# Group normalization, 3x3 convolution with bias, and residual add

A Trainium2 kernel in raw Bass, and a series of changes to it. Each change is traced through the code, then its result is given.

Eight images sit in SBUF as four pairs of 128-partition tiles, one partition per channel and row/column parity. ScalarE and VectorE sum squares and values, the tensor engine averages them over each group through `avg`, and ScalarE writes the normalized 33 by 33 quarter into one of two `gs` buffers. Four matmuls per 11-row chunk form the convolution in one of two PSUM tensors; VectorE adds it and the bias back into the image in place, while GpSimd adds the bias to the remaining rows and columns. The helper `put` records semaphore counts as tokens, emits a wait only for counts an engine has not yet learned, and `emit_loop` folds the tensor engine's stream after the prologue into a loop of four rounds. DMAs load from the sync and ScalarE queues, finished tiles are stored from the sync queue, and a closing assertion and `sem_clear` end the kernel.

## The reference

~~~python
import numpy as np
import jax
import jax.numpy as jnp
def _softmax(x, axis=-1):
    return jax.nn.softmax(x, axis=axis)
def _gelu(x):
    return jax.nn.gelu(x, approximate=True)
def _silu(x):
    return jax.nn.silu(x)
def _sigmoid(x):
    return jax.nn.sigmoid(x)
def _layernorm(x, axis=-1, eps=1e-5):
    m = jnp.mean(x, axis=axis, keepdims=True)
    v = jnp.var(x, axis=axis, keepdims=True)
    return (x - m) / jnp.sqrt(v + eps)
def _scatter_add(tgt, idx, src, axis=0):
    return tgt.at[idx].add(src)
def _segment_sum(src, seg, n):
    return jax.ops.segment_sum(src, seg, n)
kernel_name = 'mk_conv_preact_d1_conv_nchw32_a35970'
def setup_inputs(seed: int = 0):
    np.random.seed(seed)
    _w = jnp.asarray
    def _rec_inputs():
        import jax
        import jax.numpy as jnp
        _gk = jax.random.key(seed)
        x = -0.0002928 + 1 * jax.random.normal(jax.random.fold_in(_gk, 1), (8, 32, 128, 128), jnp.float32)
        return x
    x = _rec_inputs()
    def _L0_conv_setup():
        import jax, jax.numpy as jnp
        import numpy as np
        key = jax.random.key(seed)
        k1, k2, k3 = jax.random.split(key, 3)
        x = jax.random.normal(k1, (8, 32, 128, 128), dtype=jnp.float32)
        weight = jax.random.normal(k2, (32, 32, 3, 3), dtype=jnp.float32)
        bias = jax.random.normal(k3, (32,), dtype=jnp.float32)
        return {'x': x, 'weight': weight, 'bias': bias, 'stride': 1, 'padding': 1}
    _L0_conv_all = _L0_conv_setup()
    _L0_conv_in = {k: v for k, v in _L0_conv_all.items() if k in ('weight', 'bias', )}
    del _L0_conv_all
    return {
        "x": x,
        "L0_conv_weight": _L0_conv_in["weight"],
        "L0_conv_bias": _L0_conv_in["bias"],
    }
def reference(x, L0_conv_weight, L0_conv_bias):
    import jax
    import jax.numpy as jnp
    def _L0_conv_ref(x, weight, bias, stride, padding):
        import jax, jax.numpy as jnp
        import numpy as np
        B, C, H, W = x.shape
        O, _, K, _ = weight.shape
        fft_H = 2 ** int(np.ceil(np.log2(H + K - 1)))
        fft_W = 2 ** int(np.ceil(np.log2(W + K - 1)))
        px = jnp.pad(x, ((0, 0), (0, 0), (0, fft_H - H), (0, fft_W - W)))
        fx = jnp.fft.fft2(px, norm='ortho')
        pw = jnp.pad(weight, ((0, 0), (0, 0), (0, fft_H - K), (0, fft_W - K)))
        wf = jnp.fft.fft2(pw, norm='ortho')
        fout = jnp.einsum('bihw,oihw->bohw', fx, wf)
        sp = jnp.fft.ifft2(fout, norm='ortho').real
        out_h = (H + 2 * padding - K) // stride + 1
        out_w = (W + 2 * padding - K) // stride + 1
        sh = (fft_H - out_h) // 2
        sw = (fft_W - out_w) // 2
        out = sp[:, :, sh:sh + out_h, sw:sw + out_w]
        return out + bias[None, :, None, None]
    def _gn(v, G=16, eps=1e-5):
        B_, C_, H_, W_ = v.shape
        g = v.reshape(B_, G, C_ // G, H_, W_)
        m = jnp.mean(g, axis=(2, 3, 4), keepdims=True)
        s = jnp.var(g, axis=(2, 3, 4), keepdims=True)
        return ((g - m) / jnp.sqrt(s + eps)).reshape(v.shape)
    def _ln_c(v, eps=1e-6):
        m = jnp.mean(v, axis=1, keepdims=True)
        s = jnp.var(v, axis=1, keepdims=True)
        return (v - m) / jnp.sqrt(s + eps)
    def _ln_t(v, eps=1e-5):
        m = jnp.mean(v, axis=-1, keepdims=True)
        s = jnp.var(v, axis=-1, keepdims=True)
        return (v - m) / jnp.sqrt(s + eps)
    def _to_tokens(v):
        B_, C_, H_, W_ = v.shape
        return v.reshape(B_, C_, H_ * W_).transpose(0, 2, 1)
    def _from_tokens(t, like):
        B_, C_, H_, W_ = like.shape
        return t.transpose(0, 2, 1).reshape(B_, C_, H_, W_)
    x = x + _L0_conv_ref(_gn(x), L0_conv_weight, L0_conv_bias, 1, 1)
    return x
~~~

## The kernel

This version passes the check below.

~~~python
import concourse.bass as bass
from concourse import mybir
F32 = mybir.dt.float32
AF = mybir.ActivationFunctionType
ALU = mybir.AluOpType
P = 128
EPS = 1e-5
FFT = 256
FILL = 8
BANK = 512
LANDED = 16
class Queues:
    def __init__(self, nc):
        self.nc = nc
        self.names = {"pe": nc.tensor, "dve": nc.vector, "act": nc.scalar, "pool": nc.gpsimd, "sp": nc.sync}
        self.sems = {}
        self.done = {}
        self.seen = {name: {} for name in self.names}
        self.kept = None
        for name in self.names:
            if name != "sp":
                self.sems[name] = nc.alloc_semaphore(f"done_{name}")
                self.done[name] = 0
    def semaphore(self, name):
        self.sems[name] = self.nc.alloc_semaphore(name)
        self.done[name] = 0
    def _learn(self, name, token):
        for of, value in token.items():
            self.seen[name][of] = max(self.seen[name].get(of, 0), value)
    def __call__(self, name, emit, *needs, mark=False, adds=None):
        engine, seen = self.names[name], self.seen[name]
        if name == "pe" and self.kept is not None:
            self.kept.append((emit, [(of, token[of]) for token, of in needs if seen.get(of, 0) < token[of]], mark))
            for token, of in needs:
                self._learn(name, token)
            if not mark:
                return None
            self.done[name] += 1
            return {**seen, name: self.done[name]}, name
        waits = {}
        for token, of in needs:
            if seen.get(of, 0) < token[of]:
                waits[of] = max(waits.get(of, 0), token[of])
        for token, of in needs:
            self._learn(name, token)
        waits = list(waits.items())
        for of, value in waits[:-1]:
            engine.wait_ge(self.sems[of], value)
        op = emit(engine)
        if waits:
            of, value = waits[-1]
            op.wait_op(self.sems[of], value, "sem-ge")
        if adds is not None:
            of, by = adds, LANDED
        elif mark:
            of, by = name, int(mark)
        else:
            return None
        op.then_inc(self.sems[of], by)
        self.done[of] += by
        return {**seen, of: self.done[of]}, of
    @staticmethod
    def ahead(token, by):
        token, of = token
        return {**token, of: token[of] - by}, of
    def emit_loop(self, times, steps):
        kept, self.kept = self.kept, None
        size = len(kept) // times
        assert size * times == len(kept)
        rounds = [kept[k * size : (k + 1) * size] for k in range(times)]
        seen, plan = {}, []
        for place in range(size):
            waits = {}
            for k in range(times):
                assert rounds[k][place][2] == rounds[0][place][2]
                for of, value in rounds[k][place][1]:
                    value -= k * steps[of]
                    if value > seen.get(of, 0):
                        seen[of] = waits[of] = value
            plan.append(waits)
        for waits in plan:
            for of, value in waits.items():
                assert 0 < value and value + (times - 1) * steps[of] <= self.done[of], (of, value)
        engine = self.names["pe"]
        values, at = {}, {}
        for of in steps:
            first = next(plan[place][of] for place in range(size) if of in plan[place])
            values[of] = engine.alloc_register(f"value_{of}")
            at[of] = first
            engine.reg_mov(values[of], at[of])
        begin = dict(at)
        with engine.Fori(0, times):
            for place in range(size):
                emit, _, mark = rounds[0][place]
                for of, value in plan[place].items():
                    if value != at[of]:
                        engine.reg_add(values[of], values[of], value - at[of])
                        at[of] = value
                    engine.wait_ge(self.sems[of], values[of])
                op = emit(engine)
                if mark:
                    op.then_inc(self.sems["pe"], 1)
            for of in steps:
                engine.reg_add(values[of], values[of], begin[of] + steps[of] - at[of])
def conv_preact_kernel(nc: bass.Bass, x: bass.AP, wb: bass.AP, out: bass.AP):
    NPAIR, _, _, H, W = x.shape
    B = 2 * NPAIR
    C = P // 4
    LO = (FFT - 2 * H) // 4 - 1
    N = H - LO
    ROWS = 11
    NCHUNK = N // ROWS
    def sbuf(name, *shape):
        return nc.alloc_sbuf_tensor(name, list(shape), F32).ap()
    def psum(name, *shape):
        return nc.alloc_psum_tensor(name, list(shape), F32).ap()
    put = Queues(nc)
    pairs = [sbuf(f"x{pair}", P, 2, H, W) for pair in range(NPAIR)]
    xts = [pairs[img // 2][:, img % 2] for img in range(B)]
    wb_sb = sbuf("wb_sb", *wb.shape)
    loaded = {}
    def load(to, of, *needs, by="sp"):
        name = f"load{len(put.sems)}"
        put.semaphore(name)
        return put(by, lambda e: e.dma_start(to, of), *needs, adds=name)
    weights_in = load(wb_sb, wb, by="act")
    eps = sbuf("eps", P, 1)
    eps_ok = put("pool", lambda e: e.memset(eps, EPS * FFT * FFT), mark=True)
    loaded[0] = []
    for half in range(2):
        rows = slice(half * H // 2, (half + 1) * H // 2)
        loaded[0].append((rows.stop, load(xts[0][:, rows, :], x[0, :, 0, rows, :], eps_ok)))
    for img in range(1, 4):
        loaded[img] = [(H, load(xts[img], x[img // 2, :, img % 2]))]
    for pair in range(2, NPAIR):
        loaded[2 * pair] = loaded[2 * pair + 1] = [(H, load(pairs[pair], x[pair]))]
    def rows_in(img, last):
        return [token for k, (_, token) in enumerate(loaded[img]) if k == 0 or loaded[img][k - 1][0] < last]
    NUMBERS = 8 * H * W
    pair = sbuf("pair", P, P // 2, 2)
    w_sb = sbuf("w_sb", P, 4 * P)
    half = sbuf("half", P, 2 * C)
    avg = sbuf("avg", P, P)
    warm = sbuf("warm", P, 1)
    idle = sbuf("idle", P, 1)
    bias_sb = sbuf("bias_sb", P, 1)
    pair_ok = put("pool", lambda e: e.memset(pair, 1.0 / NUMBERS), mark=True)
    for step, base in ((-1, 0), (1, 1)):
        pair_ok = put(
            "pool",
            lambda e: e.affine_select(
                out=pair, in_=pair, pattern=[[2 * step, P // 2], [0, 2]], base=base,
                channel_multiplier=-step, compare_op=ALU.is_ge, fill=0.0,
            ),
            pair_ok, mark=True,
        )
    pair2 = pair.rearrange("p a b -> p (a b)")
    pair_ok = put(
        "pool", lambda e: e.tensor_add(half, pair2[:, 0 : 2 * C], pair2[:, 2 * C : 4 * C]), pair_ok, mark=True
    )
    avg_ok = put(
        "pool",
        lambda e: e.tensor_add(
            avg.rearrange("p (q c) -> p q c", q=4), *(
                half[:, k * C : (k + 1) * C].unsqueeze(1).to_broadcast([P, 4, C]) for k in range(2)
            )
        ),
        pair_ok, mark=True,
    )
    put("act", lambda e: e.activation(warm, eps, AF.Sqrt), eps_ok)
    gs = [sbuf(f"g{k}", P, N, N) for k in range(2)]
    first_sums = sbuf("first_sums", P, 2, 2)
    sums = [sbuf(f"sums{k}", P, 3) for k in range(2)]
    unused = sbuf("unused", P, H * W)
    origins = [sbuf(f"origin{img}", P, 1) for img in range(B)]
    squares = [sbuf(f"square{img}", P, 1) for img in range(B)]
    variances = [sbuf(f"var{img}", P, 1) for img in range(B)]
    stds = [sbuf(f"std{img}", P, 1) for img in range(B)]
    rstds = [sbuf(f"rstd{img}", P, 2) for img in range(B)]
    pss = [psum(f"ps{k}", P, NCHUNK, BANK) for k in range(2)]
    ps_ms = psum("ps_m", P, BANK)
    ps_w = psum("ps_w", P, BANK)
    first_ok, pilot_ok, origin_ok, sums_ok, group_ok, means_read = {}, {}, {}, {}, {}, {}
    normal, conv_ok, biased, added = {}, {}, {}, {}
    def take_first(img, *needs):
        first_ok[img] = put(
            "pool", lambda e: e.tensor_copy(sums[(img - 1) % 2][:, 2:3], xts[img][:, 0, 0:1]),
            *rows_in(img, 1), *needs, *([group_ok[img - 3]] if img > 3 else []), mark=True,
        )
    def pilot(img):
        pilot_ok[img] = put(
            "pe", lambda e: e.matmul(ps_w[:, img : img + 1], avg, xts[img][:, 0, 0:1], start=True, stop=True),
            *rows_in(img, 1), avg_ok, mark=True,
        )
    def to_sum(img, part):
        return first_sums[:, part, :] if img == 0 else sums[img % 2]
    def parts(img):
        return [slice(0, H // 2), slice(H // 2, H)] if img == 0 else [slice(0, H)]
    def sum_up(img):
        sums_ok.setdefault(img, [])
        for k, rows in enumerate(parts(img)):
            piece = xts[img][:, rows, :].rearrange("p h w -> p (h w)")
            sums_ok[img].append(
                put(
                    "dve",
                    lambda e: e.tensor_reduce(to_sum(img, k)[:, 0:1], piece, mybir.AxisListType.X, ALU.add),
                    *rows_in(img, rows.stop), *([group_ok[img - 2]] if img > 1 else []), mark=True,
                )
            )
    def pilot_back(img):
        of = ps_w[:, img : img + 1] if img < 2 else ps_ms[:, 2:3]
        origin_ok[img] = put(
            "act",
            lambda e: e.activation(origins[img], of, AF.Identity, scale=-float(NUMBERS // 8)),
            pilot_ok[img] if img < 2 else group_ok[img - 1], mark=True,
        )
    def sum_squares(img):
        sums_ok.setdefault(img, [])
        for k, rows in enumerate(parts(img)):
            piece = xts[img][:, rows, :].rearrange("p h w -> p (h w)")
            sums_ok[img].append(
                put(
                    "act",
                    lambda e: e.activation(
                        unused[:, rows.start * W : rows.stop * W], piece, AF.Square, bias=origins[img],
                        accum_out=to_sum(img, k)[:, 1:2],
                    ),
                    origin_ok[img], *rows_in(img, rows.stop), *([group_ok[img - 2]] if img > 1 else []), mark=True,
                )
            )
    def group(img, part=0):
        last = len(parts(img)) - 1
        of = to_sum(img, part)
        ok = put(
            "pe",
            lambda e: e.matmul(
                ps_ms[:, 0 : of.shape[1]], avg, of, start=(part == 0), stop=(part == last)
            ),
            *(sums_ok[img][part :: last + 1]), *([first_ok[img + 1]] if img and img + 1 < B else []),
            avg_ok, *means_read.get(img - 1, ()), mark=part == last,
        )
        if part == last:
            group_ok[img] = ok
    def take_std(img):
        square_ok = put(
            "act",
            lambda e: e.activation(squares[img], ps_ms[:, 0:1], AF.Square, bias=origins[img]),
            group_ok[img], origin_ok[img], mark=True,
        )
        var_ok = put(
            "dve",
            lambda e: e.tensor_scalar(variances[img], ps_ms[:, 1:2], squares[img], None, op0=ALU.subtract),
            square_ok, mark=True,
        )
        std_ok = put(
            "act",
            lambda e: e.activation(stds[img], variances[img], AF.Sqrt, bias=eps, scale=float(FFT * FFT)),
            var_ok, mark=True,
        )
        rstd_ok = put("dve", lambda e: e.reciprocal(rstds[img][:, 0:1], stds[img]), std_ok, mark=True)
        shift_ok = put(
            "dve",
            lambda e: e.tensor_scalar(
                rstds[img][:, 1:2], ps_ms[:, 0:1], rstds[img][:, 0:1], -1.0, op0=ALU.mult, op1=ALU.mult
            ),
            rstd_ok, mark=True,
        )
        means_read[img] = (shift_ok,)
    def normalize(img):
        xt, g, rstd = xts[img], gs[img % 2], rstds[img]
        normal[img] = []
        if img + 1 == B:
            ok = put(
                "act",
                lambda e: e.activation(
                    g, xt[:, LO:H, LO:W], AF.Identity, bias=rstd[:, 1:2], scale=rstd[:, 0:1]
                ),
                *means_read[img], *rows_in(img, H), *conv_ok.get(img - 2, ()), mark=3,
            )
            normal[img] = [put.ahead(ok, 2), put.ahead(ok, 1)]
            sums_ok[B] = [ok, put("dve", lambda e: e.tensor_copy(idle, eps), eps_ok, mark=True)]
            return
        for rows in (slice(0, ROWS + 1), slice(ROWS + 1, N)) if img == 0 else (slice(0, N),):
            ok = put(
                "act",
                lambda e: e.activation(
                    g[:, rows, :], xt[:, LO + rows.start : LO + rows.stop, LO:W], AF.Identity,
                    bias=rstd[:, 1:2], scale=rstd[:, 0:1],
                ),
                *means_read[img], *rows_in(img, H), *conv_ok.get(img - 2, ()), mark=rows.start == 0,
            )
            if ok:
                normal[img].append(ok)
        pilot_back(img + 1)
        normal[img].append(origin_ok[img + 1])
    def add_bias(*imgs):
        xt = pairs[imgs[0] // 2] if len(imgs) == 2 else xts[imgs[0]].unsqueeze(1)
        low = xt[:, :, N:H, :].rearrange("p b h w -> p b (h w)")
        right = xt[:, :, 0:N, N:W]
        free = [token for img in imgs for token in (*normal[img], *sums_ok[img])]
        free += [bias_ok] + ([warm_ok] if 0 in imgs else [])
        marks = (len(imgs) == 2 or imgs[0] >= B - 2, True)
        tokens = [
            put("pool", lambda e: e.tensor_scalar(part, part, 1.0, bias_sb, op0=ALU.mult, op1=ALU.add), *free, mark=mark)
            for part, mark in zip((low, right), marks)
        ]
        for img in imgs:
            biased[img] = [token for token in tokens if token]
    def multiply(img, n, products=range(4)):
        g = gs[img % 2]
        ps = pss[img % 2][:, n, 0 : ROWS * N].rearrange("p (r w) -> p r w", w=N)
        for k in products:
            dr, dc = k // 2, k % 2
            rows = min(ROWS, N - dr - n * ROWS)
            top = n * ROWS + dr
            needs = [normal[img][min(n, 1)]] + added.get(img - 2, [])
            ok = put(
                "pe",
                lambda e, k=k, dc=dc, rows=rows, top=top: e.matmul(
                    ps[:, 0:rows, 0 : N - dc], w_sb[:, k * P : (k + 1) * P],
                    g[:, top : top + rows, dc:N],
                    start=(k == 0), stop=(k == 3),
                ),
                *needs, mark=k == 3,
            )
        if ok:
            conv_ok[img] = [ok]
    def add(img, first, last):
        part = xts[img][:, first * ROWS : last * ROWS, 0:N].rearrange("p (n r) w -> p n r w", r=ROWS)
        ps = pss[img % 2][:, first:last, 0 : ROWS * N].rearrange("p n (r w) -> p n r w", w=N)
        ok = put(
            "dve",
            lambda e: e.scalar_tensor_tensor(part, in0=ps, scalar=bias_sb, in1=part, op0=ALU.add, op1=ALU.add),
            *conv_ok[img], bias_ok, mark=True,
        )
        added.setdefault(img, []).append(ok)
    put.semaphore("stored")
    def store(to, of, *needs):
        return put("sp", lambda e: e.dma_start(to, of), *needs, adds="stored")
    def finished(*imgs):
        return [token for img in imgs for token in (*biased[img], *added[img])]
    def keep_warm(first, times, *needs):
        piece = xts[0][:, first : first + FILL, :].rearrange("p h w -> p (h w)")
        for _ in range(times):
            ok = put(
                "pe", lambda e: e.matmul(pss[1][:, 0, :], avg, piece, start=True, stop=True),
                *rows_in(0, first + FILL), *needs, mark=True,
            )
        return ok
    pilot(0)
    pilot_back(0)
    sum_up(0)
    sum_squares(0)
    keep_warm(0, 2)
    group(0, 0)
    taps = wb_sb[:, 0 : 15 * C].rearrange("p (a b o) -> p a b o", a=5, b=3)
    w5 = w_sb.rearrange("p (dr dc r k) -> p dr dc r k", dr=2, dc=2, r=2)
    places = {
        0: ((0, slice(0, 1), slice(2, 3)), (1, slice(0, 2), slice(0, 2))),
        1: ((0, slice(0, 2), slice(1, 3)), (1, slice(1, 2), slice(0, 1))),
    }
    w_zero = put("pool", lambda e: e.memset(w_sb, 0.0), mark=True)
    for q in range(4):
        rin, cin = q // 2, q % 2
        to = slice(q * C, (q + 1) * C)
        bias_ok = put("pool", lambda e: e.tensor_copy(bias_sb[to, :], wb_sb[:, 15 * C : 15 * C + 1]), weights_in, mark=True)
        for dc, c, b in places[cin]:
            w_ok = put(
                "pool",
                lambda e: e.tensor_copy(
                    w5[to, :, dc, :, c.start * C : c.stop * C],
                    taps[:, 1 - rin : 5 - rin, b, :].rearrange("p (dr r) b o -> p dr r (b o)", dr=2),
                ),
                w_zero, weights_in, mark=True,
            )
    group(0, 1)
    warm_ok = keep_warm(0, 1, w_ok)
    pilot(1)
    take_std(0)
    normalize(0)
    take_first(2, w_ok)
    sum_squares(1)
    sum_up(1)
    for img in range(B):
        more = img + 1 < B
        put.kept = []
    for img in range(B):
        multiply(img, 0)
        multiply(img, 1, range(3))
        if img:
            add(img - 1, 0, NCHUNK)
            if img == 4:
                store(out[img // 2 - 1], pairs[img // 2 - 1], *finished(img - 2, img - 1))
            elif img > 4:
                store(out[(img - 1) // 2, :, (img - 1) % 2], xts[img - 1], *finished(img - 1))
        group(img + 1)
        multiply(img, 1, range(3, 4))
        if img + 1 < B:
            take_std(img + 1)
            normalize(img + 1)
            if img < B - 4:
                take_first(img + 3)
            if img == B - 5:
                take_first(img + 4)
            if img in (0, 2):
                add_bias(img, img + 1)
            elif img > 2:
                add_bias(img + 1)
        multiply(img, 2)
        if img + 2 < B:
            sum_squares(img + 2)
            sum_up(img + 2)
        if img == 2:
            store(out[0], pairs[0], sums_ok[4][0], *finished(0, 1))
    xt, to = xts[B - 1], out[NPAIR - 1, :, 1]
    store(to[:, N:H, :], xt[:, N:H, :], biased[B - 1][0])
    add(B - 1, 0, 2)
    add(B - 1, 2, NCHUNK)
    stored = store(to[:, 0:N, :], xt[:, 0:N, :], biased[B - 1][1], *added[B - 1])
    put.emit_loop(NPAIR, {"act": 2 * 5, "dve": 2 * 5, "pool": 2 * 2})
    seen = dict(put.seen["sp"])
    for of, value in stored[0].items():
        seen[of] = max(seen.get(of, 0), value)
    assert all(seen.get(of, 0) == done for of, done in put.done.items()), (seen, put.done)
    numbers = sorted(sem.num for sem in put.sems.values())
    assert numbers == list(range(numbers[0], numbers[0] + len(numbers)))
    end = nc.sync.sem_clear(range(numbers[0], numbers[-1] + 1))
    end.wait_op(put.sems["stored"], put.done["stored"], "sem-ge")
def kernel(x, L0_conv_weight, L0_conv_bias):
    import numpy as np
    import concourse.bacc as bacc
    from concourse.bass_utils import run_bass_kernel_spmd
    x = np.asarray(x)
    B, C, H, W = x.shape
    weight = np.asarray(L0_conv_weight)
    arrays = {
        "x_dram": np.ascontiguousarray(
            x.reshape(B // 2, 2, C, H // 2, 2, W // 2, 2).transpose(0, 4, 6, 2, 1, 3, 5)
        ).reshape(B // 2, 4 * C, 2, H // 2, W // 2),
        "wb_dram": np.concatenate(
            [
                np.insert(weight.transpose(1, 2, 3, 0)[:, [1, 2, 0, 1]], 2, 0, axis=1).reshape(C, 15 * C),
                np.asarray(L0_conv_bias).reshape(C, 1),
                np.zeros((C, 15), x.dtype),
            ],
            axis=1,
        ),
    }
    nc = bacc.Bacc("TRN2", target_bir_lowering=False, num_devices=1)
    args = [
        nc.dram_tensor(name, a.shape, mybir.dt.from_np(a.dtype), kind="ExternalInput").ap()
        for name, a in arrays.items()
    ]
    shape = arrays["x_dram"].shape
    args.append(nc.dram_tensor("out_dram", shape, F32, kind="ExternalOutput").ap())
    conv_preact_kernel(nc, *args)
    r = run_bass_kernel_spmd(nc, [arrays], core_ids=[0])
    out = np.array(r.results[0]["out_dram"]).reshape(B // 2, P, 2, H // 2, W // 2)
    out = out.reshape(B // 2, 2, 2, C, 2, H // 2, W // 2)
    return np.ascontiguousarray(out.transpose(0, 4, 3, 5, 1, 6, 2)).reshape(B, C, H, W)
~~~

## The check

Each version is built for the chip and then run in the instruction-level simulator with its race detector on. The run must end, and the outputs must be finite and agree with the reference within bounds. A version can fail by a data race (a PSUM bank conflict among them), a semaphore race, a deadlock, NaN or inf, wrong values, a read of memory that it has not written, or a refusal by the build. The simulator fills memory that was never written with NaN and refuses most reads of bytes that still belong to an earlier tile.

## Change 1, to the kernel above

This one passes the check and is taken as given; some later changes start from it.

~~~diff
--- before.py
+++ after.py
@@ -335,8 +335,9 @@
         )
         added.setdefault(img, []).append(ok)
     put.semaphore("stored")
-    def store(to, of, *needs):
-        return put("sp", lambda e: e.dma_start(to, of), *needs, adds="stored")
+    put.semaphore("moved")
+    def store(to, of, *needs, by="sp"):
+        return put(by, lambda e: e.dma_start(to, of), *needs, adds="moved" if by == "pool" else "stored")
     def finished(*imgs):
         return [token for img in imgs for token in (*biased[img], *added[img])]
     def keep_warm(first, times, *needs):
~~~

## Change 2, on top of change 1

~~~diff
--- before.py
+++ after.py
@@ -110,6 +110,9 @@
     N = H - LO
     ROWS = 11
     NCHUNK = N // ROWS
+    REST = 6
+    MOST = 126
+    LAST = 24
     def sbuf(name, *shape):
         return nc.alloc_sbuf_tensor(name, list(shape), F32).ap()
     def psum(name, *shape):
@@ -132,8 +135,12 @@
         loaded[0].append((rows.stop, load(xts[0][:, rows, :], x[0, :, 0, rows, :], eps_ok)))
     for img in range(1, 4):
         loaded[img] = [(H, load(xts[img], x[img // 2, :, img % 2]))]
-    for pair in range(2, NPAIR):
-        loaded[2 * pair] = loaded[2 * pair + 1] = [(H, load(pairs[pair], x[pair]))]
+    loaded[4] = loaded[5] = [(H, load(pairs[2], x[2]))]
+    whole, begun = pairs[3].rearrange("p b h w -> p (b h w)"), (2 * H - LAST) * W
+    source = x[3].rearrange("p b h w -> p (b h w)")
+    begin = load(whole[:, :begun], source[:, :begun])
+    loaded[6] = [(H, begin)]
+    loaded[7] = [(H - LAST, begin), (H, load(whole[:, begun:], source[:, begun:]))]
     def rows_in(img, last):
         return [token for k, (_, token) in enumerate(loaded[img]) if k == 0 or loaded[img][k - 1][0] < last]
     NUMBERS = 8 * H * W
@@ -144,6 +151,7 @@
     warm = sbuf("warm", P, 1)
     idle = sbuf("idle", P, 1)
     bias_sb = sbuf("bias_sb", P, 1)
+    turn = sbuf("turn", 6, 2, 4)[:, :, 0:2]
     pair_ok = put("pool", lambda e: e.memset(pair, 1.0 / NUMBERS), mark=True)
     for step, base in ((-1, 0), (1, 1)):
         pair_ok = put(
@@ -380,6 +388,10 @@
     take_std(0)
     normalize(0)
     take_first(2, w_ok)
+    turned = put(
+        "pool", lambda e: e.dma_start(turn, wb[0:6, 0 : 2 * C].rearrange("p (a b) -> p a b", a=2)[:, :, 0:2]),
+        adds="moved",
+    )
     sum_squares(1)
     sum_up(1)
     for img in range(B):
@@ -411,15 +423,21 @@
         if img + 2 < B:
             sum_squares(img + 2)
             sum_up(img + 2)
-        if img == 2:
-            store(out[0], pairs[0], sums_ok[4][0], *finished(0, 1))
     xt, to = xts[B - 1], out[NPAIR - 1, :, 1]
-    store(to[:, N:H, :], xt[:, N:H, :], biased[B - 1][0])
+    last = xt[:, H - REST : H, :].rearrange("p h w -> p (h w)")
+    rest = to[:, H - REST : H, :].rearrange("p h w -> p (h w)")
+    most = rest[0:MOST, :].rearrange("(b a) n -> a b n", b=3)
+    moved = store(most, last[0:MOST, :], biased[B - 1][0], turned, by="pool")
+    store(to[:, N : H - REST, :], xt[:, N : H - REST, :], biased[B - 1][0])
+    store(rest[MOST:P, :], last[MOST:P, :], biased[B - 1][0])
     add(B - 1, 0, 2)
     add(B - 1, 2, NCHUNK)
     stored = store(to[:, 0:N, :], xt[:, 0:N, :], biased[B - 1][1], *added[B - 1])
     put.emit_loop(NPAIR, {"act": 2 * 5, "dve": 2 * 5, "pool": 2 * 2})
-    seen = dict(put.seen["sp"])
+    number = put.sems["moved"].num
+    closed = put("pool", lambda e: e.dma_reset(range(number, number + 1)), moved, mark=True)
+    put("sp", lambda e: e.wait_ge(put.sems["pool"], closed[0]["pool"]))
+    seen = {**put.seen["sp"], "moved": put.done["moved"], "pool": put.done["pool"]}
     for of, value in stored[0].items():
         seen[of] = max(seen.get(of, 0), value)
     assert all(seen.get(of, 0) == done for of, done in put.done.items()), (seen, put.done)
@@ -457,5 +475,7 @@
     conv_preact_kernel(nc, *args)
     r = run_bass_kernel_spmd(nc, [arrays], core_ids=[0])
     out = np.array(r.results[0]["out_dram"]).reshape(B // 2, P, 2, H // 2, W // 2)
+    last = out[-1, :126, 1, -6:]
+    last[:] = last.reshape(3, 42, *last.shape[1:]).transpose(1, 0, 2, 3).reshape(last.shape)
     out = out.reshape(B // 2, 2, 2, C, 2, H // 2, W // 2)
     return np.ascontiguousarray(out.transpose(0, 4, 3, 5, 1, 6, 2)).reshape(B, C, H, W)
~~~

The change splits the last pair's load over two semaphores, removes the `store(out[0], ...)` block at `img == 2`, and sends part of the last image through the pool queue. Two things are to be checked: whether every pair of `out` is still written by some remaining `store`, and whether `rows_in` gives each reader of `xts[7]` the token for all rows it touches.

Inside the loop two store lines remain. `if img == 4:` writes `out[img // 2 - 1]`, which is `out[1]`. `elif img > 4:` writes `out[2, :, 0]`, `out[2, :, 1]` and `out[3, :, 0]` for `img` 5, 6 and 7. After the loop, four stores fill `out[3, :, 1]`: rows 58 to 63 in two partition ranges, rows 33 to 57, and rows 0 to 32. The deleted block held the only `store(out[0], pairs[0], ...)`.

Images 0 and 1 are therefore computed in `pairs[0]` and never leave SBUF. A quarter of `out_dram` stays unwritten and reads as NaN. The closing assertion cannot notice, because `put.done["stored"]` counts only the stores that are issued.

`loaded[7]` is split at `H - LAST`, row 40. `sum_up`, `sum_squares` and `normalize` ask for `rows_in(7, 64)` and get both tokens, since 40 < 64. `take_first` reads row 0 and gets `begin`, which covers image 6 and rows 0 to 39 of image 7. That place holds, but the output is not finite over images 0 and 1.

Verdict: it produces NaN or inf.

Result: the version produced NaN or inf.

~~~text
output 0 (8, 32, 128, 128): relative error nan (under 2e-2 is asked for); farthest at (0, 0, 0, 0): nan for -1.0942225456237793; 1048576 of 4194304 elements are not finite
~~~

## Change 3, on top of change 1

~~~diff
--- before.py
+++ after.py
@@ -110,6 +110,9 @@
     N = H - LO
     ROWS = 11
     NCHUNK = N // ROWS
+    REST = 6
+    MOST = 126
+    LAST = 24
     def sbuf(name, *shape):
         return nc.alloc_sbuf_tensor(name, list(shape), F32).ap()
     def psum(name, *shape):
@@ -132,8 +135,12 @@
         loaded[0].append((rows.stop, load(xts[0][:, rows, :], x[0, :, 0, rows, :], eps_ok)))
     for img in range(1, 4):
         loaded[img] = [(H, load(xts[img], x[img // 2, :, img % 2]))]
-    for pair in range(2, NPAIR):
-        loaded[2 * pair] = loaded[2 * pair + 1] = [(H, load(pairs[pair], x[pair]))]
+    loaded[4] = loaded[5] = [(H, load(pairs[2], x[2]))]
+    whole, begun = pairs[3].rearrange("p b h w -> p (b h w)"), (2 * H - LAST) * W
+    source = x[3].rearrange("p b h w -> p (b h w)")
+    begin = load(whole[:, :begun], source[:, :begun])
+    loaded[6] = [(H, begin)]
+    loaded[7] = [(H - LAST, begin), (H, load(whole[:, begun:], source[:, begun:]))]
     def rows_in(img, last):
         return [token for k, (_, token) in enumerate(loaded[img]) if k == 0 or loaded[img][k - 1][0] < last]
     NUMBERS = 8 * H * W
@@ -144,6 +151,7 @@
     warm = sbuf("warm", P, 1)
     idle = sbuf("idle", P, 1)
     bias_sb = sbuf("bias_sb", P, 1)
+    turn = sbuf("turn", 6, 2, 4)[:, :, 0:2]
     pair_ok = put("pool", lambda e: e.memset(pair, 1.0 / NUMBERS), mark=True)
     for step, base in ((-1, 0), (1, 1)):
         pair_ok = put(
@@ -204,7 +212,8 @@
                 put(
                     "dve",
                     lambda e: e.tensor_reduce(to_sum(img, k)[:, 0:1], piece, mybir.AxisListType.X, ALU.add),
-                    *rows_in(img, rows.stop), *([group_ok[img - 2]] if img > 1 else []), mark=True,
+                    *rows_in(img, rows.stop), *(rows_in(B - 1, H) if img == B - 2 else []),
+                    *([group_ok[img - 2]] if img > 1 else []), mark=True,
                 )
             )
     def pilot_back(img):
@@ -380,6 +389,10 @@
     take_std(0)
     normalize(0)
     take_first(2, w_ok)
+    turned = put(
+        "pool", lambda e: e.dma_start(turn, wb[0:6, 0 : 2 * C].rearrange("p (a b) -> p a b", a=2)[:, :, 0:2]),
+        adds="moved",
+    )
     sum_squares(1)
     sum_up(1)
     for img in range(B):
@@ -390,8 +403,9 @@
         multiply(img, 1, range(3))
         if img:
             add(img - 1, 0, NCHUNK)
-            if img == 4:
-                store(out[img // 2 - 1], pairs[img // 2 - 1], *finished(img - 2, img - 1))
+            if img == 2 or img == 4:
+                late = [begin] if img == 2 else []
+                store(out[img // 2 - 1], pairs[img // 2 - 1], *late, *finished(img - 2, img - 1))
             elif img > 4:
                 store(out[(img - 1) // 2, :, (img - 1) % 2], xts[img - 1], *finished(img - 1))
         group(img + 1)
@@ -411,15 +425,21 @@
         if img + 2 < B:
             sum_squares(img + 2)
             sum_up(img + 2)
-        if img == 2:
-            store(out[0], pairs[0], sums_ok[4][0], *finished(0, 1))
     xt, to = xts[B - 1], out[NPAIR - 1, :, 1]
-    store(to[:, N:H, :], xt[:, N:H, :], biased[B - 1][0])
+    last = xt[:, H - REST : H, :].rearrange("p h w -> p (h w)")
+    rest = to[:, H - REST : H, :].rearrange("p h w -> p (h w)")
+    most = rest[0:MOST, :].rearrange("(b a) n -> a b n", b=3)
+    moved = store(most, last[0:MOST, :], biased[B - 1][0], turned, by="pool")
+    store(to[:, N : H - REST, :], xt[:, N : H - REST, :], biased[B - 1][0])
+    store(rest[MOST:P, :], last[MOST:P, :], biased[B - 1][0])
     add(B - 1, 0, 2)
     add(B - 1, 2, NCHUNK)
     stored = store(to[:, 0:N, :], xt[:, 0:N, :], biased[B - 1][1], *added[B - 1])
     put.emit_loop(NPAIR, {"act": 2 * 5, "dve": 2 * 5, "pool": 2 * 2})
-    seen = dict(put.seen["sp"])
+    number = put.sems["moved"].num
+    closed = put("pool", lambda e: e.dma_reset(range(number, number + 1)), moved, mark=True)
+    put("sp", lambda e: e.wait_ge(put.sems["pool"], closed[0]["pool"]))
+    seen = {**put.seen["sp"], "moved": put.done["moved"], "pool": put.done["pool"]}
     for of, value in stored[0].items():
         seen[of] = max(seen.get(of, 0), value)
     assert all(seen.get(of, 0) == done for of, done in put.done.items()), (seen, put.done)
@@ -457,5 +477,7 @@
     conv_preact_kernel(nc, *args)
     r = run_bass_kernel_spmd(nc, [arrays], core_ids=[0])
     out = np.array(r.results[0]["out_dram"]).reshape(B // 2, P, 2, H // 2, W // 2)
+    last = out[-1, :126, 1, -6:]
+    last[:] = last.reshape(3, 42, *last.shape[1:]).transpose(1, 0, 2, 3).reshape(last.shape)
     out = out.reshape(B // 2, 2, 2, C, 2, H // 2, W // 2)
     return np.ascontiguousarray(out.transpose(0, 4, 3, 5, 1, 6, 2)).reshape(B, C, H, W)
~~~

The change splits the last pair's load over two semaphores, adds a wait to image 6's `sum_up`, moves the `out[0]` store earlier, and stores part of the last image from the pool queue. Two things are to be checked: whether readers of `xts[7]` wait for both loads where they need rows of both, and whether `moved` is fully waited for before `dma_reset` and `sem_clear`.

`begin` carries 128 - 24 = 104 rows of the pair: image 6 whole and rows 0 to 39 of image 7. For image 7, `sum_up`, `sum_squares` and `normalize` call `rows_in` with 64, and 40 < 64 adds the tail's token to `begin`. `take_first(7)` reads row 0 and needs `begin` alone. `add_bias(7)` waits for `normal[7]` and `sums_ok[7]`, and `add` waits for `conv_ok[7]`, which follows `normalize`. Every access to rows 40 to 63 thus lies behind both loads. The extra need on image 6's reduce only holds DVE for a load that SP has already issued.

The `out[0]` store comes after `add(1, 0, NCHUNK)` and passes `finished(0, 1)`, so its writers are covered.

`moved` gets 16 from `turned` and 16 from the pool store, which itself needs `turned`, so the two are never in flight together. `dma_reset` needs the token `moved`, value 32, and then raises the pool count. SP waits for `closed[0]["pool"]` before it reaches `sem_clear`, so the entries written into `seen` by hand match real waits.

Verdict: it passes the check.

Result: the version passed the check.

## Change 4, on top of change 3

~~~diff
--- before.py
+++ after.py
@@ -122,9 +122,10 @@
     xts = [pairs[img // 2][:, img % 2] for img in range(B)]
     wb_sb = sbuf("wb_sb", *wb.shape)
     loaded = {}
-    def load(to, of, *needs, by="sp"):
-        name = f"load{len(put.sems)}"
-        put.semaphore(name)
+    def load(to, of, *needs, by="sp", shared=None):
+        name = shared or f"load{len(put.sems)}"
+        if not shared:
+            put.semaphore(name)
         return put(by, lambda e: e.dma_start(to, of), *needs, adds=name)
     weights_in = load(wb_sb, wb, by="act")
     eps = sbuf("eps", P, 1)
@@ -212,8 +213,7 @@
                 put(
                     "dve",
                     lambda e: e.tensor_reduce(to_sum(img, k)[:, 0:1], piece, mybir.AxisListType.X, ALU.add),
-                    *rows_in(img, rows.stop), *(rows_in(B - 1, H) if img == B - 2 else []),
-                    *([group_ok[img - 2]] if img > 1 else []), mark=True,
+                    *rows_in(img, rows.stop), *([group_ok[img - 2]] if img > 1 else []), mark=True,
                 )
             )
     def pilot_back(img):
~~~

The change gives `load` an optional `shared` semaphore that no call passes, and removes the wait on image 7's loads from image 6's `sum_up`. Two things are to be checked: whether every later reader or writer of `xts[7]` still waits for the tail load itself or through a token, and whether image 6's `tensor_reduce` reads only rows that `begin` covers.

No call passes `shared`, so `shared or f"load{len(put.sems)}"` gives every load its own name and semaphore, and the two loads of `pairs[3]` stay separate. For image 7, `sum_squares` and `sum_up` ask for `rows_in(7, 64)`, which contains the tail's token because 40 < 64; `normalize(7)` asks for the same. `take_first(7)` reads row 0, which `begin` covers. `add_bias(7)` needs `normal[7]` and `sums_ok[7]`, `add` needs `conv_ok[7]`, which follows `normalize(7)`, and the stores need `biased[7]` and `added[7]`. Every access that touches rows 40 to 63 still stands behind the tail load.

Image 6's `tensor_reduce` reads `xts[6]`, elements 0 to 4095 of each partition of `pairs[3]`. `begin` fills elements 0 to 6655, and `loaded[6]` is `[(H, begin)]`, so `rows_in(6, 64)` supplies the one token required.

The tail load writes elements 6656 to 8191, so it may still be in flight during that reduce without overlap. The removed need took away a DVE wait and no increment, so the counts used by `emit_loop` stay the same.

Verdict: it passes the check.

Result: the version passed the check.

## Change 5, to the kernel above

~~~diff
--- before.py
+++ after.py
@@ -144,6 +144,8 @@
     warm = sbuf("warm", P, 1)
     idle = sbuf("idle", P, 1)
     bias_sb = sbuf("bias_sb", P, 1)
+    turn = sbuf("turn", 6, 2, 4)[:, :, 0:2]
+    eps_ok = put("pool", lambda e: e.memset(eps, EPS * FFT * FFT), mark=True)
     pair_ok = put("pool", lambda e: e.memset(pair, 1.0 / NUMBERS), mark=True)
     for step, base in ((-1, 0), (1, 1)):
         pair_ok = put(
~~~

The change allocates an unused `turn` buffer and adds a second pool memset of `eps` with the same value, rebinding `eps_ok` to it. Two things are to be checked: whether the two memsets of `eps` are ordered against each other as the race detector requires, and whether the pool counts that `emit_loop` and the closing assertion use stay consistent with one more increment.

The kernel already writes `eps` with a pool memset before the loads of `x`. That call marks `done_pool` to 1, and its token is `eps_ok`. The added line issues another pool memset of the same 128 by 1 tensor, but passes no needs. In `put`, `waits` is built only from `needs`, so it stays empty and the second write goes out with an increment and no wait. By contrast, the `affine_select` that rewrites `pair` passes `pair_ok` and so waits on `done_pool`.

The Trainium skill's page "GPSIMD Engine Reference" says a Pool instruction's completion does not hold back the next one. Nothing orders the two writes of `eps` as the race detector requires, so the added memset is a data race. On a chip each core would write its own 16 partitions twice with one constant, so no value would be harmed.

The counts do stay consistent. The extra increment precedes the loop, so later pool tokens and `put.done["pool"]` both rise by one, and the step of `2 * 2` is unaffected. `turn` is never accessed. The unordered write of `eps` alone fails the version.

Verdict: it fails with a data race.

Result: the version failed with a data race.

~~~text
RaceCondition: Single-core race (core 0)
WRITE(eps) without proper synchronization with prior op WRITE(eps) which is Pool instruction #5, but this WRITE is only synchronized with Pool instructions through #4.
Prior Instruction I-50 :  PL Memset out=[dt.float32@eps_set:[[1, 128], [1, 1]]] mode=Const constant=1059571116  update:S[done_pool]++1
Current Instruction I-58 :  PL Memset out=[dt.float32@eps_set:[[1, 128], [1, 1]]] mode=Const constant=1059571116  update:S[done_pool]++1
~~~
